# A change to a kernel

A Trainium2 kernel in raw Bass. Each change is traced through the code before it is run; then its result is given, and at the end why.

## The inputs

From the reference program:

~~~python
kernel_name = 'mk_gnn_resnorm_d4_gnn_r8_49c298'
~~~

The reference program's inputs, by name, type and shape:

~~~text
x: float32 [12500, 32]
src: int32 [412500]
dst: int32 [412500]
edge_attr_32: float32 [412500, 32]
edge_weight: float32 [412500]
L1_gnn_eps: float32 [5]
L1_gnn_W1: float32 [5, 32, 32]
L1_gnn_b1: float32 [5, 32]
L1_gnn_W2: float32 [5, 32, 32]
L1_gnn_b2: float32 [5, 32]
L2_gnn_weight: float32 [32, 32]
L3_gnn_w_src: float32 [32]
L3_gnn_w_tgt: float32 [32]
L3_gnn_gate_bias: float32 [1]
~~~

## The kernel

This version passes the check below. Parts that the changes do not touch are left out, as marked.

~~~python
from contextlib import ExitStack
import concourse.bass as bass
from concourse import mybir
F32 = mybir.dt.float32
BF16 = mybir.dt.bfloat16
I32 = mybir.dt.int32
ALU = mybir.AluOpType
ACT = mybir.ActivationFunctionType
X = mybir.AxisListType.X
P = 128
D = 32
G = 62
EC = P * G
HB = 98
NP = HB * P
BG = 14
BPC = HB // BG
SBG = 10
SBPC = -(-HB // SBG)
ROWS = P * HB
REC = D + 1
WIN = 256
YA = D + 1
BANK = 512
EPS = 1e-5
# ... lines 26 to 32 stand in the diff
    def __init__(self, turn, slot):
        self.turn, self.slot = turn, slot
        self.number = 2 * turn + slot
class Block:
    layout = (BPC, BG)
    def __init__(self, turn, place):
        self.turn, self.place = turn, place
        self.per_chunk, self.n = self.layout
        self.per_turn = 2 * self.per_chunk
        self.number = self.per_turn * turn + place
        self.chunk = 2 * turn + place // self.per_chunk
        self.par = place // self.per_chunk
        self.b = place % self.per_chunk
        self.slot = place % 2
        self.h0 = self.n * self.b
        self.n = min(self.n, HB - self.h0)
        self.hs = slice(self.h0, self.h0 + self.n)
        self.across = slice(self.h0 * P, (self.h0 + self.n) * P)
    def ahead(self, k):
        past, place = divmod(self.place + k, self.per_turn)
        return type(self)(self.turn + past, place)
class SourceBlock(Block):
    layout = (SBPC, SBG)
def build_program(nc, x, src, dst, edge_attr, edge_weight, eps, w1, b1, w2, b2, w_lin, w_src, w_tgt,
                  gate_bias, out):
    N = x.shape[0]
    E = src.shape[0]
    L = eps.shape[0]
    NCH = -(-E // EC)
    TURNS = NCH // 2
    BLOCKS = NCH * BPC
    SBLOCKS = NCH * SBPC
    FULL = (NCH - 1) * EC
    LAST_P = (E - FULL) // G
    LAST_G = (E - FULL) % G
    NT = NP + 2 * P
    QUADS = E // (QUAD * TILE)
    TILES = QUAD * QUADS
    REST = N - (P - 1) * HB
    assert NCH % 2 == 0 and x.shape[1] == D and 0 < REST <= HB
    assert 96 <= LAST_P < P - 1 and LAST_G > 0 and E % (QUAD * TILE) == 0
    slot_dram = [nc.dram_tensor(f"slot_table{c}", (ROWS + EC, REC), F32, kind="Internal").ap() for c in range(NCH)]
    row_dram = nc.dram_tensor("row_table", (NCH, 2, HB, P), BF16, kind="Internal").ap()
    w_dram = nc.dram_tensor("slot_weight", (NCH, P, HB), F32, kind="Internal").ap()
    x2p_dram = nc.dram_tensor("x2_parts", (NT, 3 * D), BF16, kind="Internal").ap()
    bp_dram = nc.dram_tensor("target_parts", (NT, 4), BF16, kind="Internal").ap()
    t_dram = nc.dram_tensor("node_table", (NT, D), F32, kind="Internal").ap()
    y_dram = nc.dram_tensor("gated_table", (NT, D + 2), F32, kind="Internal").ap()
    z_dram = nc.dram_tensor("sum_table", (NT, REC), F32, kind="Internal").ap()
    with ExitStack() as ctx:
        def sb(name, shape, dt=F32, scope=ctx):
            return scope.enter_context(nc.sbuf_tensor(name, shape, dt))
        def sem(name):
            return ctx.enter_context(nc.semaphore(name))
# ... lines 87 to 104 left out
        recs = sb("recs", [P, 2, G, REC], F32, early)
# ... lines 106 to 137 left out
        before = sb("before", [P, 2, 31, HB, 2], BF16, sort)
# ... lines 139 to 180 left out
                words = small[:, :, :, :, :].rearrange("p r a n t -> p (r a n t)").bitcast(F32)
                self.w1_row = words[:, 0:P]
                self.w2_row = words[:, P:2 * P]
                self.wt = words[:, 2 * P:4 * P].rearrange("p (a g) -> p a g", a=2)
                self.inner = words[:, 4 * P:6 * P].rearrange("p (a g) -> p a g", a=2)
                self.inner2 = words[:, 6 * P:8 * P].rearrange("p (a g) -> p a g", a=2)
                self.b2_all = words[:, 8 * P:8 * P + D]
                self.vec_src = words[:, 8 * P + D:8 * P + 2 * D]
                self.vec_tgt = words[:, 8 * P + 2 * D:8 * P + 3 * D]
                self.b1_col = words[:, 9 * P:9 * P + 1]
                self.scale = words[:, 9 * P + 1:9 * P + 2]
                self.bias = words[:, 9 * P + 2:9 * P + 3]
                self.a = words[:, 10 * P:10 * P + HB]
                self.b = words[:, 11 * P:11 * P + HB]
                self.b_left = words[:, 12 * P:12 * P + HB]
                self.b_parts = words[:, 13 * P:13 * P + 2 * HB].bitcast(BF16).rearrange("p (b q) -> p b q", q=4)
        class GeneralRoom:
            def __init__(self, words):
                at = [0]
                def take(n, dt=F32):
                    at[0] += n
                    piece = words[0:TILE, at[0] - n:at[0]]
                    return piece if dt is F32 else piece.bitcast(dt)
                self.ends = take(2 * QUAD, I32).rearrange("p (a j) -> p a j", a=2)
                self.attr = take(QUAD * D).rearrange("p (j f) -> p j f", f=D)
                self.weight = take(QUAD)
                self.got, self.got2 = take(D + 2), take(D + 2)
                self.key, self.dump, self.count, self.logit, self.moved = (take(1), take(1), take(1), take(1),
                                                                           take(1))
                self.target = take(1, I32)
                self.wide, self.same, self.lower = take(TILE), take(TILE), take(TILE)
                self.msg, self.totals = take(REC), take(REC)
        gen = GeneralRoom(agg)
        room01 = NodeRoom(lo_bc, hot_d)
        room23 = NodeRoom(dl_bc, hot_d3)
        rooms = (room01, room01, room23, room23)
        grid = banks[:, :, :].rearrange("p c n -> p (c n)")[:, 0:HB * D].rearrange("p (b f) -> p b f", f=D)
        def far(bank, first, n):
            return banks[:, bank, first:first + n].bitcast(BF16).rearrange("p (h t) -> p h t", t=2)
        words_of = lambda tile: tile[:, :, :].rearrange("p h t -> p (h t)").bitcast(F32)
        far_h, far_r, far_lo, far_dl, far_d = (far(7, P, HB), far(7, 2 * P, P), far(7, 3 * P, G // 2),
                                               far(7, 3 * P + G // 2, G // 2), far(5, 0, WIN))
        groups = [range(h, min(h + 4, HB)) for h in range(0, HB, 4)]
        made, numbered, edges_in, x_in, cleared = (sem("made"), sem("numbered"), sem("edges_in"),
                                                   sem("x_in"), sem("cleared"))
        lows_made, lows_turned, base_made, base_spread, digits_made = (
            sem("lows_made"), sem("lows_turned"), sem("base_made"), sem("base_spread"), sem("digits_made"))
        hot_h_made, grouped, group_copied, prefixed, prefix_copied = (
            sem("hot_h_made"), sem("grouped"), sem("group_copied"), sem("prefixed"), sem("prefix_copied"))
        ranked, moved_made, moved_done, lodl_made, rows_turned, rows_copied = (
            sem("ranked"), sem("moved_made"), sem("moved_done"), sem("lodl_made"), sem("rows_turned"),
            sem("rows_copied"))
        rows_out = [sem(f"rows_out{s}") for s in (0, 1)]
        recs_in = [sem(f"recs_in{s}") for s in (0, 1)]
        slots_zeroed = [sem(f"slots_zeroed{s}") for s in (0, 1)]
        scattered = [sem(f"scattered{s}") for s in (0, 1)]
        staged, spent = sem("staged"), sem("spent")
        worst_made, worst_summed, flagged = sem("worst_made"), sem("worst_summed"), sem("flagged")
        hot_t_made = [sem(f"hot_t_made{q}") for q in range(4)]
        hot_d_made = [sem(f"hot_d_made{q}") for q in range(4)]
        gathered = [sem(f"gathered{q}") for q in range(4)]
        taken = [sem(f"taken{q}") for q in range(4)]
        first_made = {q: sem(f"first_made{q}") for q in (1, 2, 3)}
        rest_made = {q: sem(f"rest_made{q}") for q in (1, 2, 3)}
        second_made = {q: sem(f"second_made{q}") for q in (1, 2, 3)}
        msg_made = {q: sem(f"msg_made{q}") for q in (1, 2, 3)}
        summed = [sem(f"summed{q}") for q in range(4)]
        added = {q: sem(f"added{q}") for q in (0, 1, 3)}
        lo_in = [sem(f"lo_in{r}") for r in range(SBPC)]
        rec_back = [sem(f"rec_back{r}") for r in range(BPC)]
        dl_in = [sem(f"dl_in{r}") for r in range(BPC)]
        w_copied, w_out = sem("w_copied"), [sem(f"w_out{s}") for s in (0, 1)]
        chunk_in = [[sem(f"chunk_in{q}_{s}") for s in (0, 1)] for q in range(2)]
        logits_made, gated = sem("logits_made"), sem("gated")
        nodes_zeroed = sem("nodes_zeroed")
        turned = {q: sem(f"turned{q}") for q in (0, 1, 3)}
        params_cleared = {q: sem(f"params_cleared{q}") for q in (1, 2)}
        params_in = {q: sem(f"params_in{q}") for q in (1, 2)}
        tabled = sem("tabled")
        inner_made = {q: sem(f"inner_made{q}") for q in (1, 2)}
        inner_turned = {q: sem(f"inner_turned{q}") for q in (1, 2)}
        inner_copied = {q: sem(f"inner_copied{q}") for q in (1, 2)}
        hidden, rectified = sem("hidden"), sem("rectified")
        projected = {q: sem(f"projected{q}") for q in (1, 2)}
        evacuated = {q: sem(f"evacuated{q}") for q in (1, 2)}
        centred = [sem(f"centred{q}") for q in range(4)]
        rooted = [sem(f"rooted{q}") for q in range(4)]
        ready = [sem(f"ready{q}") for q in range(4)]
        stored = [sem(f"stored{q}") for q in range(4)]
        deg_made, deg_rooted = sem("deg_made"), sem("deg_rooted")
        ends_in, extra_in = lo_in[0:4], lo_in[4]
        rows_got = [[hot_t_made[j] for j in range(QUAD)], [hot_d_made[j] for j in range(QUAD)]]
        ends_got = rec_back[0:QUAD]
        tile_out = [dl_in[0:QUAD], [taken[j] for j in range(QUAD)]]
        keys_made, keys_turned = lo_in[5:7]
        same_made, tile_sum, totals_made = rec_back[4:7]
        tiles_done, z_zeroed, z_back = dl_in[4:7]
        gate_in, gate_out = chunk_in[0]
        quads_done = chunk_in[1][0]
        gen_ready = w_copied
        before_used, parts_made, passed = sem("before_used"), sem("parts_made"), sem("passed")
        def tables_zeroed(j):
            return 16 + 16 * min(BATCH * (j + 1), NCH - 2)
        def wait_alone(eng, semaphore, value):
            eng.wait_ge(semaphore, value)
            eng.sem_inc(passed, 1)
        def chunks(eng, first=0):
            with eng.Fori(first, TURNS - 1) as i:
                for slot in (0, 1):
                    yield Chunk(i, slot), False
            for slot in (0, 1):
                yield Chunk(TURNS - 1, slot), slot == 1
        def sweep(eng):
            with eng.Fori(0, TURNS - 1) as i:
                for place in range(14):
                    yield Block(i, place), 14
            for place in range(14):
                yield Block(TURNS - 1, place), 13 - place
        def source_sweep(eng):
            with eng.Fori(0, TURNS - 1) as i:
                for place in range(2 * SBPC):
                    yield SourceBlock(i, place), 2 * SBPC
            for place in range(2 * SBPC):
                yield SourceBlock(TURNS - 1, place), 2 * SBPC - 1 - place
        def straight():
            for n in range(BLOCKS):
                yield Block(n // 14, n % 14), BLOCKS - 1 - n
        def window_base(eng, entry):
            reg = eng.alloc_register(nc.get_next_instruction_name() + "_base")
            eng.load([reg], windows[0:1, bass.ds(entry, 1)])
            return eng.snap(reg, donate=True, min_val=0, max_val=NP)
        def fast_or_general(eng, fast, general):
            eng.wait_ge(flagged, 1)
            irregular = eng.value_load(flag[0:1, 0:1], min_val=0, max_val=1)
            with eng.If(irregular < 1):
                fast()
            with eng.Else():
                general()
        def node_view(table, cols):
            return table[0:NP, cols].rearrange("(l h) f -> l h f", h=HB)
        row = lambda v: v.rearrange("(a n) -> a n", a=1)
        last_layer = L - 1
        general_tables = (x, t_dram[0:N, :], t_dram[0:N, :], y_dram[0:N, :])
        block = ctx.enter_context(nc.Block())
        @block.sync
        def _(sp):
            sp.wait_ge(cleared, 2)
            for values, tile in ((src, src_n), (dst, dst_n)):
                sp.dma_start(tile[:, 0:NCH - 1, :], values[0:FULL].rearrange("(c p g) -> p c g", p=P, g=G)
                             ).then_inc(edges_in, 16)
                sp.dma_start(tile[0:LAST_P, NCH - 1, :],
                             values[FULL:FULL + LAST_P * G].rearrange("(p g) -> p g", g=G)).then_inc(edges_in, 16)
                sp.dma_start(tile[LAST_P:LAST_P + 1, NCH - 1, 0:LAST_G], row(values[E - LAST_G:E])
                             ).then_inc(edges_in, 16)
            sp.dma_start(dst_n[LAST_P:LAST_P + 1, NCH - 1, LAST_G:G], row(dst[E - (G - LAST_G):E])
                         ).then_inc(edges_in, 16)
            for p in range(LAST_P + 1, P):
                sp.dma_start(dst_n[p:p + 1, NCH - 1, :], row(dst[E - G:E])).then_inc(edges_in, 16)
            def zero_slots(number, zeroed):
                sp.dma_start(slot_dram[number][0:ROWS, :].rearrange(
                    "(p r) q -> p (r q)", p=P).rearrange("p (a w) -> p a w", a=BG),
                    zeros[:, :].unsqueeze(1).to_broadcast([P, BG, BG * REC // 2])
                ).then_inc(zeroed, 16)
            def zero_batch(j):
                sp.wait_ge(slots_zeroed[0], tables_zeroed(j - 1))
                for number in range(2 + BATCH * j, min(2 + BATCH * (j + 1), NCH)):
                    zero_slots(number, slots_zeroed[0])
            def load_recs(c):
                for k, (first, end) in enumerate(SPANS):
                    if c.turn and end < G:
                        sp.wait_ge(spent, (len(SPANS) - 1) * (c.number - 2) + k + 1)
                    elif c.turn:
                        sp.wait_ge(scattered[c.slot], 16 * G * c.turn)
                    sp.dma_start(recs[:, c.slot, first:end, 0:D],
                                 edge_attr[bass.ds(c.number * EC, EC), :].rearrange(
                                     "(p g) f -> p g f", g=G)[:, first:end, :]).then_inc(recs_in[c.slot], 16)
                sp.dma_start(w_now[:, c.slot, :],
                             edge_weight[bass.ds(c.number * EC, EC)].rearrange("(p g) -> p g", g=G)
                             ).then_inc(recs_in[c.slot], 16)
            def load_last_recs(c):
                mid_row = FULL + LAST_P * G
                sp.dma_start(recs[0:LAST_P, c.slot, :, 0:D],
                             edge_attr[FULL:mid_row, :].rearrange("(p g) f -> p g f", g=G)
                             ).then_inc(recs_in[c.slot], 16)
                sp.dma_start(recs[LAST_P:LAST_P + 1, c.slot, 0:LAST_G, 0:D],
                             edge_attr[mid_row:E, :].rearrange("(p g) f -> p g f", p=1)
                             ).then_inc(recs_in[c.slot], 16)
                sp.dma_start(w_now[0:LAST_P, c.slot, :],
                             edge_weight[FULL:mid_row].rearrange("(p g) -> p g", g=G)
                             ).then_inc(recs_in[c.slot], 16)
                sp.dma_start(w_now[LAST_P:LAST_P + 1, c.slot, 0:LAST_G], row(edge_weight[mid_row:E])
                             ).then_inc(recs_in[c.slot], 16)
            for slot in (0, 1):
                zero_slots(slot, slots_zeroed[slot])
                load_recs(Chunk(0, slot))
            sp.dma_start(xs[0:P - 1, :, :], x[0:(P - 1) * HB, :].rearrange("(l h) f -> l h f", h=HB)
                         ).then_inc(x_in, 16)
            sp.dma_start(xs[P - 1:P, 0:REST, :], x[(P - 1) * HB:N, :].rearrange("(l h) f -> l h f", h=REST)
                         ).then_inc(x_in, 16)
            sp.dma_start(x2p_dram[NP:NT, :].rearrange("(a p) q -> p a q", p=P),
                         zeros[:, 0:3 * D].bitcast(BF16).rearrange("p (a q) -> p a q", a=2)
                         ).then_inc(nodes_zeroed, 16)
            with nc.allow_non_contiguous_dma(reason="rows of four"):
                sp.dma_start(bp_dram[NP:NT, :].rearrange("(a p) q -> p a q", p=P),
                             zeros[:, 0:4].bitcast(BF16).rearrange("p (a q) -> p a q", a=2)
                             ).then_inc(nodes_zeroed, 16)
            zero_batch(0)
            for number in range(2, NCH):
                c = Chunk(number // 2, number % 2)
                if number < NCH - 1:
                    load_recs(c)
                else:
                    sp.wait_ge(scattered[c.slot], 16 * G * c.turn)
                    load_last_recs(c)
                if BATCH * (number - 1) + 2 < NCH:
                    zero_batch(number - 1)
            sp.wait_ge(nodes_zeroed, 32)
            def load_params(layer):
                room = rooms[layer]
                if layer == 1:
                    sp.wait_ge(params_cleared[1], 2)
                    for q in range(4):
                        d = slice(q * D, (q + 1) * D)
                        sp.dma_start(room.w1_row[d, d], w1[last_layer, :, :]).then_inc(params_in[1], 16)
                        sp.dma_start(room.w2_row[d, d], w2[last_layer, :, :]).then_inc(params_in[1], 16)
                        sp.dma_start(room.b1_col[d, :], b1[last_layer, :].rearrange("(n a) -> n a", a=1)
                                     ).then_inc(params_in[1], 16)
                    sp.dma_start(room.b2_all, b2[last_layer:last_layer + 1, :].to_broadcast([P, D])
                                 ).then_inc(params_in[1], 16)
                    sp.dma_start(room.scale, row(eps)[:, last_layer:last_layer + 1].to_broadcast([P, 1])
                                 ).then_inc(params_in[1], 16)
                if layer == 2:
                    sp.wait_ge(params_cleared[2], 1)
                    for q in range(4):
                        d = slice(q * D, (q + 1) * D)
                        sp.dma_start(room.wt[d, 0, d], w_lin).then_inc(params_in[2], 16)
                    sp.dma_start(room.vec_src, row(w_src).to_broadcast([P, D])).then_inc(params_in[2], 16)
                    sp.dma_start(room.vec_tgt, row(w_tgt).to_broadcast([P, D])).then_inc(params_in[2], 16)
                    sp.dma_start(room.bias, row(gate_bias).to_broadcast([P, 1])).then_inc(params_in[2], 16)
            def store_out():
                sp.wait_ge(ready[3], 1)
                sp.dma_start(out[0:(P - 1) * HB, :].rearrange("(l h) f -> l h f", h=HB), xs[0:P - 1, :, :]
                             ).then_inc(stored[3], 16)
                sp.dma_start(out[(P - 1) * HB:N, :].rearrange("(l h) f -> l h f", h=REST), xs[P - 1:P, 0:REST, :]
                             ).then_inc(stored[3], 16)
                sp.wait_ge(stored[3], 32)
            def load_dl(blk):
                sp.dma_start(dl_bc[:, blk.across],
                             row_dram[bass.ds(blk.chunk, 1), 1, blk.h0:blk.h0 + BG, :]
                             .rearrange("c h r -> c (h r)").to_broadcast([P, BG * P])
                             ).then_inc(dl_in[blk.b], 16)
            def load_lo3(blk):
                sp.dma_start(lo_bc3[:, blk.b, :],
                             row_dram[bass.ds(blk.chunk, 1), 0, blk.h0:blk.h0 + BG, :]
                             .rearrange("c h r -> c (h r)").to_broadcast([P, BG * P])
                             ).then_inc(lo_in[blk.b], 16)
            def load_chunk(q, chunk, par):
                base = window_base(sp, chunk + 1)
                if q == 0:
                    sp.dma_start(x_win[:, par, :, :], x2p_dram[bass.ds(base, WIN), :].rearrange(
                        "(a p) f -> p a f", p=P)).then_inc(chunk_in[0][par], 16)
                    sp.dma_start(w_chunk[:, par, :], w_dram[bass.ds(chunk, 1), :, :].rearrange(
                        "c p h -> (c p) h")).then_inc(chunk_in[0][par], 16)
                else:
                    with nc.allow_non_contiguous_dma(reason="rows of four"):
                        sp.dma_start(b_win[:, par, :, :], bp_dram[bass.ds(base, WIN), :].rearrange(
                            "(a p) f -> p a f", p=P)).then_inc(chunk_in[1][par], 16)
            def fast():
# ... lines 449 to 457 left out
                for blk, more in sweep(sp):
                    if blk.b == 1 and more >= BPC - 1:
                        sp.wait_ge(taken[2], blk.number)
                        load_chunk(0, blk.chunk + 1, 1 - blk.par)
# ... lines 462 to 473 left out
                for blk, more in sweep(sp):
                    if blk.b == 1 and more >= BPC - 1:
                        sp.wait_ge(taken[3], blk.number)
                        load_chunk(1, blk.chunk + 1, 1 - blk.par)
# ... lines 478 to 499 left out
                    load_tiles(layer)
                    sp.wait_ge(tiles_done, layer + 1)
                    sp.dma_start(rooms[layer].hs, node_view(z_dram, slice(0, D))).then_inc(z_back, 16)
                    if layer == 2:
                        with nc.allow_non_contiguous_dma(reason="one word per node"):
                            sp.dma_start(deg[:, :].unsqueeze(2), node_view(z_dram, slice(D, D + 1))
                                         ).then_inc(z_back, 16)
                    load_params(layer)
                    if layer < 3:
                        sp.wait_ge(ready[layer], 1)
                    if layer < 2:
                        sp.dma_start(node_view(t_dram, slice(0, D)), xs[:, :, :]).then_inc(stored[layer], 16)
                        sp.wait_ge(stored[layer], 16)
                    if layer == 2:
                        sp.dma_start(node_view(y_dram, slice(0, D)), room23.hs).then_inc(stored[2], 16)
                        with nc.allow_non_contiguous_dma(reason="one word per node"):
                            sp.dma_start(node_view(y_dram, slice(D, D + 1)), room23.a.unsqueeze(2)
                                         ).then_inc(stored[2], 16)
                            sp.dma_start(node_view(y_dram, slice(D + 1, D + 2)), room23.b.unsqueeze(2)
                                         ).then_inc(stored[2], 16)
                        sp.wait_ge(stored[2], 48)
                store_out()
            fast_or_general(sp, fast, general)
        @block.gpsimd
        def _(pool):
            pool.memset(ident[:, :], 0.0).then_inc(made, 1)
            pool.memset(ones[:, :], 1.0).then_inc(made, 1)
            pool.memset(below[:, :], 1.0).then_inc(made, 1)
            pool.memset(earlier[:, :, :], 1.0).then_inc(made, 1)
            pool.wait_ge(made, 4)
            pool.affine_select(out=ident[:, :], in_=ident[:, :], compare_op=ALU.not_equal, fill=1.0,
                               base=0, pattern=[[-1, P]], channel_multiplier=1).then_inc(numbered, 1)
            pool.affine_select(out=below[:, :], in_=below[:, :], compare_op=ALU.is_gt, fill=0.0,
                               base=0, pattern=[[1, P]], channel_multiplier=-1).then_inc(numbered, 1)
            pool.affine_select(out=earlier[:, :, :], in_=earlier[:, :, :], compare_op=ALU.is_gt, fill=0.0,
                               base=0, pattern=[[1, G], [0, P]], channel_multiplier=-1).then_inc(numbered, 1)
            for tile, pattern, base, mult in (
                    (part_col[:, 0:1], [[0, 1]], 0, 1), (part_col[:, 1:2], [[0, 1]], 1, 1),
                    (part_col[:, 2:3], [[0, 1]], 1 + P, 1), (iota_h[:, :, :], [[1, HB], [0, 2]], 0, 0),
                    (iota_r[:, :, :], [[1, P], [0, 2]], 0, 0), (iota_d[:, :, :], [[1, WIN], [0, 2]], 1, 0), (edge_no[:, :], [[1, G]], 0, G)):
                pool.iota(tile, pattern=pattern, base=base, channel_multiplier=mult,
                          allow_small_or_imprecise_dtypes=True).then_inc(numbered, 1)
            def scatter_chunk(c, loads):
                pool.wait_ge(ranked, c.number + 1)
                pool.wait_ge(recs_in[c.slot], 16 * (len(SPANS) + 1) * c.turn + 16 * loads)
                if c.turn == 0:
                    pool.wait_ge(slots_zeroed[c.slot], 16)
                else:
                    pool.wait_ge(slots_zeroed[0], tables_zeroed((c.number - 2) // BATCH))
                pool.tensor_copy(idx_now[:, c.slot, :], idx[:, c.number, :]).then_inc(staged, 1)
                pool.tensor_copy(recs[:, c.slot, :, D], w_now[:, c.slot, :]).then_inc(staged, 1)
                pool.wait_ge(staged, 2 * c.number + 2)
                for g in range(G):
# ... lines 553 to 560 stand in the diff
                scatter_chunk(Chunk(number // 2, number % 2), 4 if number == NCH - 1 else len(SPANS) + 1)
            for slot in (0, 1):
                pool.wait_ge(scattered[slot], 16 * G * TURNS)
            def fast():
                pool.wait_ge(flagged, 1)
            def general():
                pool.affine_select(out=gen.lower, in_=ones[0:TILE, 0:TILE], compare_op=ALU.is_gt, fill=0.0,
                                   base=0, pattern=[[-1, TILE]], channel_multiplier=1).then_inc(gen_ready, 1)
                pool.iota(gen.dump, pattern=[[0, 1]], base=NP, channel_multiplier=1,
                          allow_small_or_imprecise_dtypes=True).then_inc(gen_ready, 1)
                for layer in range(4):
                    table = general_tables[layer]
                    cols = table.shape[1]
                    half, past = layer // 2, 16 * QUADS * (layer % 2)
                    if layer:
                        pool.wait_ge(stored[layer - 1], 48 if layer == 3 else 16)
                    pool.wait_ge(z_zeroed, 16 * (layer + 1))
                    with pool.Fori(0, QUADS) as t:
                        wait_alone(pool, ends_in[layer], 32 * t + 32)
                        for j in range(QUAD):
                            near = 1 if layer == 2 else 0
                            pool.indirect_dma_start(
                                out=gen.got[:, 0:cols], out_offset=None, in_=table,
                                in_offset=bass.IndirectOffsetOnAxis(ap=gen.ends[:, near, j:j + 1], axis=0)
                            ).then_inc(rows_got[half][j], 16)
                            if layer == 3:
                                pool.indirect_dma_start(
                                    out=gen.got2[:, 0:cols], out_offset=None, in_=table,
                                    in_offset=bass.IndirectOffsetOnAxis(ap=gen.ends[:, 1, j:j + 1], axis=0)
                                ).then_inc(ends_got[j], 16)
                            wait_alone(pool, totals_made, QUAD * t + (TILES * layer + j + 1))
                            pool.indirect_dma_start(
                                out=z_dram, out_offset=bass.IndirectOffsetOnAxis(ap=gen.target, axis=0),
                                in_=gen.totals, in_offset=None, compute_op=ALU.add).then_inc(tile_out[half][j], 16)
                            wait_alone(pool, tile_out[half][j], 16 * t + (past + 16))
                        pool.sem_inc(quads_done, 1)
                    pool.sem_inc(tiles_done, 1)
            fast_or_general(pool, fast, general)
        across = lambda v: v.unsqueeze(2).to_broadcast([P, HB, D])
        along = lambda v: v.unsqueeze(1).to_broadcast([P, HB, D])
        @block.vector
        def _(dve):
            v = nc.vector
            v.memset(src_n[96:P, NCH - 1, :], 1 << 21)
            v.memset(zeros[:, :], 0.0)
            dve.drain().then_inc(cleared, 1)
            v.memset(xs[:, :, :], 0.0)
            v.memset(eps_col[:, :], EPS)
            v.memset(windows[:, :], NP)
            v.memset(most[:, :], 0.0)
            v.memset(band[:, :], 0.0)
            dve.drain().then_inc(cleared, 1)
            v.memset(band[:, P - 1:P], 1.0)
            dve.wait_ge(numbered, 10)
            v.tensor_copy(banks[:, 7, P:P + HB], words_of(iota_h))
            v.tensor_copy(banks[:, 7, 2 * P:3 * P], words_of(iota_r))
            v.tensor_copy(ident_bf[:, :], ident[:, :])
            v.tensor_tensor(stack[:, :], ident[:, 0:D], ident[:, D:2 * D], ALU.add)
# ... lines 619 to 694 left out
            for c, last in chunks(dve):
                if not last:
                    make_hot_h(Chunk(c.turn + c.slot, 1 - c.slot))
# ... lines 698 to 824 left out
            def add_sums(q, table, before_chunk, par, seen):
# ... lines 826 to 829 left out
                v.tensor_tensor(nodes_of, nodes_of, banks[0:3 * D, 6 + par, 0:WIN], ALU.add).then_inc(added[q], 1)
# ... lines 831 to 833 left out
            def sum_sources():
# ... lines 835 to 840 left out
                for blk, more in source_sweep(dve):
# ... lines 842 to 844 left out
                    if blk.b == 1:
                        add_sums(0, agg, blk.chunk, 1 - blk.par, blk.number + 1)
                add_sums(0, agg, NCH, 1, SBLOCKS + 2)
                dve.drain().then_inc(added[0], 1)
            def sum_edges():
# ... lines 850 to 861 left out
                for blk, more in sweep(dve):
# ... lines 863 to 871 left out
                    if blk.b == 1:
                        add_sums(1, agg, blk.chunk, 1 - blk.par, blk.number + 1)
# ... lines 874 to 877 left out
            def sum_targets():
                def take(blk):
                    dve.wait_ge(gathered[2], blk.number + 3)
                    dve.wait_ge(chunk_in[0][blk.par], 32 * blk.turn + 32)
                    v.tensor_tensor(total3[:, blk.slot], banks[:, 7, 0:BG * D].rearrange("p (g f) -> p g f", f=D),
                                    w_chunk[:, blk.par, blk.h0:blk.h0 + BG].unsqueeze(2).to_broadcast([P, BG, D]),
# ... lines 884 to 915 left out
            def sum_gated():
# ... lines 917 to 942 left out
                for blk, more in sweep(dve):
# ... lines 944 to 954 left out
                    if blk.b == 1:
                        add_sums(3, agg3, blk.chunk, 1 - blk.par, blk.number + 1)
# ... lines 957 to 960 left out
            def fast():
                dve.wait_ge(moved_done, NCH + 1)
                for slot in (0, 1):
                    dve.wait_ge(rows_out[slot], 16 * (TURNS + 1))
# ... lines 965 to 978 left out
            def general():
                dve.wait_ge(moved_done, NCH + 1)
                for slot in (0, 1):
                    dve.wait_ge(rows_out[slot], 16 * (TURNS + 1))
# ... lines 983 to 1036 left out
        def _(act):
# ... lines 1038 to 1053 left out
            def copy_moved(c):
# ... lines 1055 to 1058 left out
                act.wait_ge(rows_out[c.slot], 16 * c.turn + 16)
# ... lines 1060 to 1065 left out
            for c, last in chunks(act):
                if not last:
                    copy_prefixes(Chunk(c.turn + c.slot, 1 - c.slot))
                copy_moved(c)
            for slot in (0, 1):
                act.wait_ge(rows_out[slot], 16 * (TURNS + 1))
# ... lines 1072 to 1082 left out
                    s.copy(room.inner[0:m, g % 2, :], banks[0:m, g % 2, 0:P]).then_inc(inner_copied[layer], 1)
                if layer == 2:
                    act.wait_ge(deg_made, 1)
                    s.activation(dis[:, :], dis[:, :], ACT.Sqrt).then_inc(deg_rooted, 1)
                    for g in range(len(groups)):
                        copy_rows(g)
                if layer == 1:
                    copy_rows(0)
                    for g in range(len(groups)):
                        if g + 1 < len(groups):
                            copy_rows(g + 1)
                        act.wait_ge(hidden, g + 1)
                        if g >= 2:
                            act.wait_ge(projected[1], g - 1)
                        m = len(groups[g]) * D
                        s.activation(room.inner2[0:m, g % 2, :], banks[0:m, 2 + g % 2, 0:P], ACT.Relu,
                                     bias=room.b1_col[0:m, :]).then_inc(rectified, 1)
                root(layer)
            def load_lo(blk):
                act.dma_start(lo_bc[:, blk.across],
                              row_dram[bass.ds(blk.chunk, 1), 0, blk.hs, :]
                              .rearrange("c h r -> c (h r)").to_broadcast([P, blk.n * P])
                              ).then_inc(lo_in[blk.b], 16)
            def load_rec(blk):
                act.dma_start(rec_in[:, blk.b, :, :].rearrange("p g q -> p (g q)"),
                              slot_dram[blk.chunk][0:ROWS, :]
                              .rearrange("(p h) q -> p h q", h=HB)[:, blk.h0:blk.h0 + BG, :]
                              .rearrange("p g q -> p (g q)")).then_inc(rec_back[blk.b], 16)
            def sum_sources():
                first = SourceBlock(0, 0)
                for k in range(SBPC):
                    load_lo(first.ahead(k))
                for blk, more in source_sweep(act):
                    act.wait_ge(gathered[0], blk.number + 3)
                    act.wait_ge(summed[0], blk.number + 1)
                    for j, n in ((0, 5), (1, blk.n - 5)):
                        s.copy(msg[:, blk.slot, 5 * j:5 * j + n, :].rearrange("p g f -> p (g f)"),
                               banks[:, 2 * blk.slot + j, 0:3 * D * n]).then_inc(taken[0], 1)
                    if more >= SBPC:
                        load_lo(blk.ahead(SBPC))
            def sum_edges():
                def make_first(blk):
                    act.wait_ge(taken[1], blk.number + 1)
                    act.wait_ge(summed[1], blk.number + 1)
                    s.activation(msg[:, blk.slot, :, 0:D], total[:, blk.slot], ACT.Relu).then_inc(first_made[1], 1)
                def keep_weight(blk):
                    if blk.b == 0:
                        act.wait_ge(w_out[blk.par], 16 * blk.turn + 16)
                    s.copy(w_col[:, blk.par, blk.h0:blk.h0 + BG], rec_in[:, blk.b, :, D]).then_inc(w_copied, 1)
                    act.wait_ge(w_copied, blk.number + 1)
                    if blk.b == BPC - 1:
                        act.dma_start(w_dram[bass.ds(blk.chunk, 1), :, :].rearrange("c p h -> (c p) h"),
                                      w_col[:, blk.par, :]).then_inc(w_out[blk.par], 16)
                def load(blk):
                    if blk.b == 0:
                        act.wait_ge(scattered[blk.par], 16 * G * blk.turn + 16 * G)
                    load_rec(blk)
                    load_lo(blk)
                first = Block(0, 0)
                for k in range(BPC):
                    load(first.ahead(k))
                make_first(first)
                for blk, more in straight():
                    if more >= 1:
                        make_first(blk.ahead(1))
                    keep_weight(blk)
                    if more >= BPC:
                        load(blk.ahead(BPC))
                    act.wait_ge(rest_made[1], blk.number + 1)
                    s.copy(msg[:, blk.slot, :, D:2 * D], left[:, blk.slot]).then_inc(second_made[1], 1)
                for slot in (0, 1):
                    act.wait_ge(w_out[slot], 16 * (TURNS + 1))
            def sum_targets():
                def make_first(blk):
                    act.wait_ge(taken[2], blk.number + 1)
                    act.wait_ge(summed[2], blk.number + 1)
                    s.copy(msg_z[:, blk.slot, :, 0:D], total3[:, blk.slot]).then_inc(first_made[2], 1)
                make_first(Block(0, 0))
                for blk, more in sweep(act):
                    if more >= 1:
                        make_first(blk.ahead(1))
                    act.wait_ge(rest_made[2], blk.number + 1)
                    s.copy(msg_z[:, blk.slot, :, D + 1:2 * D + 1], left3[:, blk.slot]).then_inc(second_made[2], 1)
            def sum_gated():
                def make_gate(blk):
                    act.wait_ge(logits_made, blk.number + 1)
                    s.activation(gate[:, blk.slot, :], logit[:, blk.slot, :], ACT.Sigmoid).then_inc(gated, 1)
                def make_first(blk):
                    act.wait_ge(taken[3], blk.number + 1)
                    act.wait_ge(summed[3], blk.number + 1)
                    s.copy(msg3[:, blk.slot, :, 0:D], total3[:, blk.slot]).then_inc(first_made[3], 1)
                first = Block(0, 0)
                make_gate(first)
                make_first(first)
                make_gate(first.ahead(1))
                for blk, more in sweep(act):
                    if more >= 1:
                        make_first(blk.ahead(1))
                    act.wait_ge(rest_made[3], blk.number + 1)
                    s.copy(msg3[:, blk.slot, :, D:2 * D], left3[:, blk.slot]).then_inc(second_made[3], 1)
                    if more >= 2:
                        make_gate(blk.ahead(2))
            def fast():
                act.wait_ge(parts_made, 1)
                sum_sources()
                root(0)
                act.wait_ge(ready[0], 1)
                sum_edges()
                nodes(1)
                act.wait_ge(ready[1], 1)
                sum_targets()
# ... lines 1194 to 1206 left out
        def _(pe):
# ... lines 1208 to 1250 left out
            for c, last in chunks(pe):
                if not last:
                    count_before(Chunk(c.turn + c.slot, 1 - c.slot))
# ... lines 1254 to 1264 left out
            def nodes(layer):
# ... lines 1266 to 1274 left out
                def turn(g):
# ... lines 1276 to 1289 left out
                turn(0)
                for g in range(len(groups)):
                    if g + 1 < len(groups):
                        turn(g + 1)
# ... lines 1294 to 1310 left out
            def sum_block(q, blk, rows, hot):
# ... lines 1312 to 1314 left out
                for g in range(blk.n):
                    mm = t.matmul(banks[0:3 * D, 6 + blk.par, 0:WIN], rows[:, blk.slot, g, :],
# ... lines 1317 to 1352 left out
            def sum_targets():
# ... lines 1354 to 1357 left out
                def gather(blk):
                    pe.wait_ge(hot_t_made[2], 2 * blk.number + 2)
                    pe.wait_ge(chunk_in[0][blk.par], 32 * blk.turn + 32)
                    for g in range(BG):
                        for k in (0, 1):
                            for q in range(3):
                                mm = t.matmul(banks[:, 7, D * g:D * g + D], hot_td[:, blk.slot, k, slots_of(blk, g)],
                                              x_win[:, blk.par, k, q * D:(q + 1) * D], start=(k == 0 and q == 0),
# ... lines 1366 to 1386 left out
            def sum_gated():
                def gather(blk):
                    pe.wait_ge(hot_t_made[3], 3 * blk.number + 3)
                    pe.wait_ge(chunk_in[1][blk.par], 16 * blk.turn + 16)
                    for g in range(BG):
# ... lines 1392 to 1395 left out
                        for k in (0, 1):
                            mm = t.matmul(banks[:, blk.slot, at + YA:at + 36], hot_td[:, blk.slot, k, slots_of(blk, g)],
                                          b_win[:, blk.par, k, 0:3], start=(k == 0), stop=(k == 1))
# ... lines 1399 to 1457 left out
~~~

## The check

Each version is built for the chip and then run in the instruction-level simulator with its race detector on. The run must end, and the outputs must be finite and agree with the reference within bounds. A version can fail by a data race, a semaphore race, a deadlock, NaN or inf, wrong values, a read of memory that it has not written, or a refusal by the build. The simulator fills memory that was never written with NaN and refuses most reads of bytes that still belong to an earlier tile. The race detector takes semaphore waits and drains, with what follows from them, as order. Queue order serves between TensorE's matmuls and transposes, except in the row-tile case below; on another engine it does not order a compute instruction's write after an earlier compute instruction's read, whatever the distance. It also counts as data races, when nothing orders them, two engines on one PSUM bank and 32-partition quadrant, reads included; two matmuls from different row tiles of one tiling mode into one bank and quadrant; and two Pool instructions in which different Q7 cores both read or both write the same 16 partitions, the cores being counted from each operand's start partition. A wait on an engine's compute instruction covers its earlier compute instructions. Most reads of SBUF or PSUM bytes last written under another tensor's name are refused, padding included.

## Change 1, to the kernel above

~~~diff
--- before.py
+++ after.py
@@ -26,7 +26,8 @@
 TILE = 125
 QUAD = 4
 FILLS = 16
-RUN = 8
+STEP = 8
+LATE = 8
 SPANS = ((0, 16), (16, 32), (32, 48), (48, 62))
 BATCH = 8
 class Chunk:
@@ -553,8 +554,8 @@
                     pool.indirect_dma_start(
                         out=slot_dram[c.number], out_offset=bass.IndirectOffsetOnAxis(ap=idx_now[:, c.slot, g:g + 1], axis=0),
                         in_=recs[:, c.slot, g, :], in_offset=None).then_inc(scattered[c.slot], 16)
-                    if g % RUN == RUN - 1:
-                        pool.wait_ge(scattered[c.slot], 16 * (G * c.turn + g + 1))
+                    if g % STEP == STEP - 1 and g >= LATE:
+                        pool.wait_ge(scattered[c.slot], 16 * (G * c.turn + g + 1 - LATE))
                     if g + 1 in (16, 32, 48):
                         pool.sem_inc(spent, 1)
             for number in range(NCH):
~~~

### Trace

1. The diff, hunk by hunk.
- Hunk 1 replaces `RUN = 8` by `STEP = 8` and `LATE = 8`. No buffer or shape moves.
- Hunk 2 alters the throttle in `scatter_chunk` on Pool: which g waits, and the value waited for on `scattered[c.slot]`. Nearby are `spent`, `recs`, `idx_now` and `slot_dram`.

2. Names. `RUN` is read in the old hunk line only, as far as printed; many regions are left out, so another use cannot be excluded. `STEP` and `LATE` are plain integers at module level, like `BATCH`. No printed line clashes with them.

3. Trips of the loop, G = 62. Old condition: g = 7, 15, 23, 31, 39, 47, 55, each waiting for 16*(62*turn + g + 1), the total of all scatters issued so far on that slot. New condition: g = 7 drops out (7 >= 8 is false). For turn 0:
- g = 15: 16 scatters issued, wait for 16*8 = 128, total possible 256.
- g = 23: 24 issued, wait for 256, total possible 384.
- g = 31: wait for 384 of 512.
- g = 55: wait for 16*48 = 768 of 896.
For turn 1, g = 15 waits for 16*(62 + 8) = 1120, with 1248 issued. Every value is reachable from scatters already issued, so no deadlock arises here.

4. Can different increments meet the wait at g = 15? The incrementing line is `in_=recs[:, c.slot, g, :], in_offset=None).then_inc(scattered[c.slot], 16)`. In chunk 0 no Pool wait lies between g = 0 and g = 15, so 16 transfers share `scattered[0]`. Each contributes +1 from each of 16 engines. The value 128 can be made of transfers 0..7 in full, or of parts of 0..7 with early parts of 8..15. The Trainium skill, on DMA, states that two DMAs in flight sharing one semaphore can pass a wait before the earlier one has fully landed, and that only the full count means landed. Issue order on the Pool queue gives no completion order. The wait is thus one that different increments can meet. Under the old line the value was the sum of everything issued, so only one set of increments could reach it.

5. Is partial waiting harmless elsewhere in the printed code? `zero_batch` begins with `sp.wait_ge(slots_zeroed[0], tables_zeroed(j - 1))`, which for j = 0 is 16, before any batch increments the same semaphore. Pool's wait at 16 therefore has only one increment able to meet it. `recs_in` is likewise counted in full: four spans plus weights, 80 per turn, and the next turn's first load follows `spent`. Each of those waits has only one set of increments able to meet it; the new one does not.

6. What does `spent` now promise? At g = 15 the code runs the partial wait, then `if g + 1 in (16, 32, 48): pool.sem_inc(spent, 1)`. For chunk 2, span 0, SP waits `spent >= 3*(2-2) + 0 + 1 = 1` and then writes `recs[:, 0, 0:16, 0:D]`. Scatters 8..15 of chunk 0 read `recs[:, 0, 8..15, :]` and nothing waited for their completion. At g = 31 the promise covers span 16..31 while 24..31 may be open; at g = 47, 40..47. This is an unordered DMA read against a DMA write in SBUF: a second fault. SP reaches it only after `zero_batch(0)` and its loads of chunks 0 and 1.

7. Other users of the slot. Span 3 waits `sp.wait_ge(scattered[c.slot], 16 * G * c.turn)`, the full 992 per turn. That total closes the reuse of `recs` 48..61. It also closes the reuse of `idx_now`, since Pool's copy follows `recs_in` for all five loads of that turn. The final Pool wait, `16 * G * TURNS`, is complete too, as is the one before `load_rec`.

8. In-flight depth. Before, at most 6 left over plus 8, so 14. After, 48..61 of one chunk (14) plus 16 of the next, so 30 nominally. The Trainium skill warns of too many descriptors in the Pool carveout, but gives no count to set against this. No finding.

9. Weighing. The wait in chunk 0 at g = 15 is met first, exists on every schedule, and needs no SP progress. The overwrite of `recs` under open scatters follows with chunk 2, and would be the data race reported if the detector took the Pool queue's increments as ordered. The forecast is a semaphore race on `scattered[0]` at the first lagging wait, with the data race on `recs` behind it.

Verdict before the run: it fails with a semaphore race (chance of passing: 4 in 100).

### Result

The version failed with a semaphore race.

~~~text
SemaphoreRace: Pool (I-1419) waits for semaphore $127 scattered0 >= 128, which can be met by Pool (I-1372) (incremented it to 16), Pool (I-1375) (incremented it to 32), Pool (I-1378) (incremented it to 48), Pool (I-1381) (incremented it to 64), Pool (I-1384) (incremented it to 80), Pool (I-1387) (incremented it to 96), Pool (I-1390) (incremented it to 112), Pool (I-1393) (incremented it to 128) and also by Pool (I-1396) (incremented it to 144), Pool (I-1399) (incremented it to 160), Pool (I-1402) (incremented it to 176), Pool (I-1405) (incremented it to 192), Pool (I-1408) (incremented it to 208), Pool (I-1411) (incremented it to 224), Pool (I-1414) (incremented it to 240), Pool (I-1417) (incremented it to 256): on hardware the wait may pass after either.
~~~

## Trying a fix

Step 4 found this fault: Pool's wait `scattered0 >= 128` counts transfers 0 to 7, yet I-1396 to I-1417, transfers 8 to 15, can fill it. Step 6's early `spent` goes too. Alternate groups need separate counts, and waiters need both.

~~~diff
--- before.py
+++ after.py
@@ -283,4 +283,9 @@
         def tables_zeroed(j):
             return 16 + 16 * min(BATCH * (j + 1), NCH - 2)
+        def share(n, s):
+            return len([g for g in range(n) if g // STEP % 2 == s])
+        def all_scattered(eng, count):
+            for s in (0, 1):
+                eng.wait_ge(scattered[s], 16 * share(G, s) * count)
         def wait_alone(eng, semaphore, value):
             eng.wait_ge(semaphore, value)
@@ -352,5 +357,5 @@
                         sp.wait_ge(spent, (len(SPANS) - 1) * (c.number - 2) + k + 1)
                     elif c.turn:
-                        sp.wait_ge(scattered[c.slot], 16 * G * c.turn)
+                        all_scattered(sp, c.number - 1)
                     sp.dma_start(recs[:, c.slot, first:end, 0:D],
                                  edge_attr[bass.ds(c.number * EC, EC), :].rearrange(
@@ -392,5 +397,5 @@
                     load_recs(c)
                 else:
-                    sp.wait_ge(scattered[c.slot], 16 * G * c.turn)
+                    all_scattered(sp, c.number - 1)
                     load_last_recs(c)
                 if BATCH * (number - 1) + 2 < NCH:
@@ -554,13 +559,13 @@
                     pool.indirect_dma_start(
                         out=slot_dram[c.number], out_offset=bass.IndirectOffsetOnAxis(ap=idx_now[:, c.slot, g:g + 1], axis=0),
-                        in_=recs[:, c.slot, g, :], in_offset=None).then_inc(scattered[c.slot], 16)
-                    if g % STEP == STEP - 1 and g >= LATE:
-                        pool.wait_ge(scattered[c.slot], 16 * (G * c.turn + g + 1 - LATE))
-                    if g + 1 in (16, 32, 48):
+                        in_=recs[:, c.slot, g, :], in_offset=None).then_inc(scattered[g // STEP % 2], 16)
+                    if (g % STEP == STEP - 1 or g == G - 1) and (g >= LATE or c.number):
+                        s = (g - LATE) // STEP % 2
+                        pool.wait_ge(scattered[s], 16 * (share(G, s) * c.number + share(g // STEP * STEP, s)))
+                    if g + 1 - LATE in (16, 32, 48):
                         pool.sem_inc(spent, 1)
             for number in range(NCH):
                 scatter_chunk(Chunk(number // 2, number % 2), 4 if number == NCH - 1 else len(SPANS) + 1)
-            for slot in (0, 1):
-                pool.wait_ge(scattered[slot], 16 * G * TURNS)
+            all_scattered(pool, NCH)
             def fast():
                 pool.wait_ge(flagged, 1)
@@ -1137,5 +1142,5 @@
                 def load(blk):
                     if blk.b == 0:
-                        act.wait_ge(scattered[blk.par], 16 * G * blk.turn + 16 * G)
+                        all_scattered(act, blk.chunk + 1)
                     load_rec(blk)
                     load_lo(blk)
~~~

Each group is issued only after the preceding group on its semaphore has landed, so every group total is exact, also for SP and Activation. `spent` rises at 24, 40 and 56, once its span has been read. No semaphore is added. The risks are a left-out wait on the old totals, which could deadlock at 480 per chunk, and two scatters of neighbouring groups touching one row of `slot_dram`. Both seem unlikely. Chance of passing: 83 in 100.

The patched version passed the check.

The pass confirms that alternating groups on two counters, with every waiter for whole chunks on both, clear the race; the patched version was not run on a chip. It cures the fault and keeps the lag of eight. It gives up a counter per slot: the new wait at g = 61 leaves at most 56..61 open at a chunk's end, where the change left 48..61. The later `spent` was not tested alone.

## Why change 1 failed

The Trainium skill, on DMA, has a transfer's 16 engines finish independently, so early completions of a later transfer can fill an earlier one's count. The original shared the semaphore too, but its threshold `16 * (G * c.turn + g + 1)` was everything issued on it, so no surplus existed. On a chip (not run) `spent` could then let SP overwrite rows of `recs` still being read.

The trace in hindsight. The forecast was right, and step 4 decided it.

Step 5 is false for the last chunk: "80 per turn" holds for five loads, but `load_last_recs` makes four, adding 64, and they follow the full wait on `scattered`, not `spent`. Step 7, "all five loads of that turn", repeats this; there it is four, and `4 if number == NCH - 1` matches them.

Step 6's second fault follows from the printed lines, but no run showed it: `spent` rose at g = 15 with 8..15 uncovered. The patched version lacks it, since `g + 1 - LATE in (16, 32, 48)` raises `spent` at g = 23, 39 and 55, after waits that cover 0..15, 0..31 and 0..47.

Step 9's "needs no SP progress" is false: before its first scatter Pool waits on `recs_in` and `slots_zeroed`, which SP's DMAs raise. In the printed lines, nothing that SP issues after chunk 0's loads and zeroing is needed; how `ranked` is raised is not printed. Its remark on what the detector would otherwise report is a guess.

Step 8's depth of 30 no longer applies, as the patched version has at most 16 scatters open; its doubt about the descriptor carveout stays open.

To carry over. When a wait on a DMA semaphore is made to lag behind the DMAs issued, compare its threshold with the total that every DMA not ordered after the wait can add. If it is lower, a DMA that the wait does not count can fill it, unless that DMA is issued only after the counted ones have landed. Where it can, give the runs in flight separate semaphores or raise the threshold to that total; recheck too which DMAs any signal raised after the wait now covers.
